# A change to a kernel

A Trainium2 kernel in Tile. Each change is traced through the code before it is run; then its result is given, and at the end why.

## The inputs

From the reference program:

~~~python
kernel_name = 'mk_xattn_ffn_d2_seqx_r8_9b742b'
~~~

The reference program's inputs, by name, type and shape:

~~~text
x: float32 [128, 64, 128]
ctx_1024: float32 [128, 64, 128]
mask_SxS2_ik0: int32 [64, 64]
mask_Bx1x1xS2_if1: int32 [128, 1, 1, 64]
L0_xattn_Wq: float32 [128, 128]
L0_xattn_bq: float32 [128]
L0_xattn_Wk: float32 [128, 128]
L0_xattn_bk: float32 [128]
L0_xattn_Wv: float32 [128, 128]
L0_xattn_bv: float32 [128]
L0_xattn_Wo: float32 [128, 128]
L0_xattn_bo: float32 [128]
L0_ffn_Wr: float32 [8, 128]
L0_ffn_Wqkv: float32 [8, 128, 384]
L0_ffn_Wo: float32 [8, 128, 128]
L1_xattn_sa_wq: float32 [128, 128]
L1_xattn_sa_bq: float32 [128]
L1_xattn_sa_wk: float32 [128, 128]
L1_xattn_sa_bk: float32 [128]
L1_xattn_sa_wv: float32 [128, 128]
L1_xattn_sa_bv: float32 [128]
L1_xattn_sa_wo: float32 [128, 128]
L1_xattn_sa_bo: float32 [128]
L1_xattn_ca_wq: float32 [128, 128]
L1_xattn_ca_bq: float32 [128]
L1_xattn_ca_wk: float32 [128, 128]
L1_xattn_ca_bk: float32 [128]
L1_xattn_ca_wv: float32 [128, 128]
L1_xattn_ca_bv: float32 [128]
L1_xattn_ca_wo: float32 [128, 128]
L1_xattn_ca_bo: float32 [128]
L1_xattn_ff_w1: float32 [128, 512]
L1_xattn_ff_b1: float32 [512]
L1_xattn_ff_w2: float32 [512, 128]
L1_xattn_ff_b2: float32 [128]
L1_xattn_g1: float32 [128]
L1_xattn_b1: float32 [128]
L1_xattn_g2: float32 [128]
L1_xattn_b2: float32 [128]
L1_xattn_g3: float32 [128]
L1_xattn_b3: float32 [128]
L1_ffn_router_w: float32 [16, 128]
L1_ffn_bias: float32 [16]
L1_ffn_gate_w: float32 [16, 128, 128]
L1_ffn_up_w: float32 [16, 128, 128]
L1_ffn_down_w: float32 [16, 128, 128]
L1_ffn_sh_gate_w: float32 [128, 256]
L1_ffn_sh_up_w: float32 [128, 256]
L1_ffn_sh_down_w: float32 [256, 128]
~~~

## The kernel

This version passes the check below. Parts that the changes do not touch are left out, as marked.

~~~python
import math
from contextlib import ExitStack, contextmanager
import numpy as np
import concourse.bass as bass
import concourse.tile as tile
from concourse import mybir
from concourse.masks import make_identity
from concourse._compat import with_exitstack
F32 = mybir.dt.float32
I32 = mybir.dt.int32
AF = mybir.ActivationFunctionType
ALU = mybir.AluOpType
AX = mybir.AxisListType
PSUM = bass.MemoryType.PSUM
DRAM = bass.MemoryType.DRAM
P = 128
S = 64
NB = 8
CH = NB * S
T = CH // P
NH = 16
HD = P // NH
NP = NH // 2
NR = 4
E0 = 8
KT = 8
ROT = 64
E1 = 16
NG, TKG, TOPK = 4, 2, 4
EPG = E1 // NG
NEG = -1.0e30
HUGE = 3.0e38
VECS = [
    "L0_xattn_bq", "L0_xattn_bk", "L0_xattn_bv",
# ... lines 35 to 38 left out
ROWS = [
    "L0_xattn_bo", "L1_xattn_sa_bo", "L1_xattn_ca_bo", "L1_xattn_ff_b2",
    "L1_xattn_g1", "L1_xattn_b1", "L1_xattn_g2", "L1_xattn_b2", "L1_xattn_g3", "L1_xattn_b3",
]
MATS = [
    "L0_xattn_Wq", "L0_xattn_Wk", "L0_xattn_Wv", "L0_xattn_Wo",
    "L1_xattn_sa_wq", "L1_xattn_sa_wk", "L1_xattn_sa_wv", "L1_xattn_sa_wo",
    "L1_xattn_ca_wq", "L1_xattn_ca_wk", "L1_xattn_ca_wv", "L1_xattn_ca_wo",
]
C_M4, C_BM, C_RK, C_COS, C_SIN, C_TRI, C_END = 0, 4, 132, 134, 198, 262, 518
def rearranged(a, pattern, **sizes):
    sides = []
    for side in pattern.split("->"):
        groups, inside = [], False
        for w in side.replace("(", " ( ").replace(")", " ) ").split():
            if w in "()":
                inside = w == "("
                groups += [[]] if inside else []
            elif inside:
                groups[-1].append(w)
            else:
                groups.append([w])
        sides.append(groups)
    left, right = sides
    for g, n in zip(left, a.shape):
        known = math.prod(sizes[w] for w in g if w in sizes)
        sizes.update({w: n // known for w in g if w not in sizes})
    names = [w for g in left for w in g]
    a = a.reshape([sizes[w] for w in names]).transpose([names.index(w) for g in right for w in g])
    return a.reshape([math.prod(sizes[w] for w in g) for g in right])
class Banks:
    def __init__(self, pool, slots):
        self.tile, self.slots = pool.tile, slots
class Buf:
    def __init__(self, pool, shape, name, tag, slots, dtype, real=None, turn=None):
        self.name, self.turn, self.line = name, turn, False
        self.pool, self.shape, self.tag, self.slots, self.dtype, self.real = pool, shape, tag, slots, dtype, real
        self.writers, self.readers, self.left, self.free_at, self.slot = [], [], 0, 0.0, None
class View:
    def __init__(self, buf, shadow, steps=()):
        self.buf, self.shadow, self.steps = buf, shadow, steps
    def __getitem__(self, k):
        return View(self.buf, self.shadow[k], self.steps + (("__getitem__", (k,), {}),))
    def rearrange(self, pattern, **kw):
        return View(self.buf, rearranged(self.shadow, pattern, **kw), self.steps + (("rearrange", (pattern,), kw),))
    def unsqueeze(self, i):
        return View(self.buf, np.expand_dims(self.shadow, i), self.steps + (("unsqueeze", (i,), {}),))
    def to_broadcast(self, shape):
        return View(self.buf, np.broadcast_to(self.shadow, shape), self.steps + (("to_broadcast", (shape,), {}),))
    def place(self):
        v = self.buf.real
        for name, args, kw in self.steps:
            v = getattr(v, name)(*args, **kw)
        return v
def elements(v):
    shape = v.shadow.shape if isinstance(v, View) else v.shape
    return math.prod(shape[1:])
def large(v):
    if isinstance(v, View):
        return not isinstance(v.buf.pool, Banks) and elements(v) > 1
    return hasattr(v, "shape") and elements(v) > 1
class Op:
    def __init__(self, n, engine, chunk):
        self.n, self.engine, self.chunk = n, engine, chunk
        self.calls, self.us, self.late, self.mode = [], 0.0, 0.1, None
        self.deps, self.then, self.waits, self.ready, self.start, self.end = set(), [], 0, 0.0, 0.0, 0.0
        self.bufs, self.news, self.line_up, self.done = [], [], [], False
class Plan:
    def __init__(self, tc, window, prompt=(), pace=0):
        self.prompt, self.pace = prompt, pace
        self.tc, self.nc, self.window = tc, tc.nc, window
        self.ops, self.chunk, self.group = [], 0, None
        self.tags, self.turns = {}, {}
        nc = tc.nc
        self.V, self.A, self.G, self.T, self.Y = (
            Recorder(self, e, n) for e, n in ((nc.vector, "V"), (nc.scalar, "A"), (nc.gpsimd, "G"), (nc.tensor, "T"), (nc.sync, "Y"))
        )
    def new(self, pool, shape, name, slots=None, dtype=F32, tag=None, in_turn=False):
        tag = name if tag is None else tag
        slots = pool.slots[tag] if isinstance(pool, Banks) else slots
        turn = None
        if in_turn:
            turn = self.turns.setdefault(tag, [0, 0])
            turn[0] += 1
            turn = (turn, turn[0])
        return View(Buf(pool, shape, name, tag, slots, dtype, turn=turn), np.broadcast_to(np.int8(0), shape))
    def held(self, tile):
        return View(Buf(None, list(tile.shape), None, None, 0, None, tile), np.broadcast_to(np.int8(0), list(tile.shape)))
    @contextmanager
    def one(self, us=None, line_up=()):
        self.group = []
        yield
        calls, self.group = self.group, None
        op = self._add(calls, us)
        op.line_up = [v.buf for v in line_up]
        for b in op.line_up:
            b.line = True
    def record(self, engine, eng, method, args, kw):
        call = (engine, eng, method, args, kw)
        if self.group is not None:
            self.group.append(call)
        else:
            self._add([call], None)
# ... lines 142 to 148 left out
        for engine, _, method, args, kw in calls:
# ... lines 150 to 180 left out
    def free_slots(self, b):
        return self.tags.setdefault((id(b.pool), b.tag), [0.0] * b.slots)
    def leaves(self, op, b):
        return all(
            all(d.done or b in d.bufs for d in x.deps) and all(min(self.free_slots(n)) < math.inf for n in x.news)
            for x in op.then if b in x.bufs
        )
    def run(self):
# ... lines 189 to 265 left out
        for op in order:
            for b in op.news:
                b.real = b.pool.tile(b.shape, b.dtype, name=b.name, tag=f"{b.tag}.{b.slot}", bufs=1)
# ... lines 269 to 274 left out
class Recorder:
    def __init__(self, plan, eng, name):
        self.plan, self.eng, self.name = plan, eng, name
    def __getattr__(self, method):
        return lambda *args, **kw: self.plan.record(self.name, self.eng, method, args, kw)
def duration(engine, method, out, args, kw):
    n = elements(out)
    if engine == "T":
# ... lines 283 to 286 left out
        one = max(0.00084 * n, 0.00087 * max(m, 64))
# ... lines 288 to 291 left out
    ins = [v for v in (*args[1:], *kw.values()) if hasattr(v, "shape") or isinstance(v, View)]
    n = max([n, *map(elements, ins)])
    if engine == "A":
        scaled = hasattr(kw.get("scale"), "shape") or isinstance(kw.get("scale"), View)
        return (0.35 if scaled else 0.06) + n * 0.00083, 0.2, None
    if engine == "V":
        return 0.06 + n / 960 + (0.12 if method == "tensor_scalar" and len(ins) == 3 and n > P else 0.0), 0.15, None
    if kw.get("op") == ALU.pow or ALU.pow in args:
        return 1.0, 0.1, None
    whole = [v for v in ins if isinstance(v, View) and not any(k[0] == "to_broadcast" for k in v.steps)]
    return 0.1 + n * (0.0023 if len(whole) > 1 and min(map(elements, whole)) == n else 0.0019), 0.1, None
@with_exitstack
def two_layers(ctx: ExitStack, tc: tile.TileContext, a: dict, out: bass.AP):
    nc = tc.nc
    n_seq = a["x"].shape[0]
    NCH = n_seq // NB
    const = ctx.enter_context(tc.tile_pool(name="const", bufs=1))
    kept = ctx.enter_context(tc.tile_pool(name="kept", bufs=1, space=DRAM))
    ident = const.tile([P, P], F32, name="ident")
    make_identity(nc, ident)
    cst = const.tile([P, C_END], F32, name="cst")
    nc.sync.dma_start(out=cst, in_=a["consts"])
    vec = const.tile([P, len(VECS) + 4], F32, name="vec")
    nc.sync.dma_start(out=vec, in_=a["vecs"])
    col = {n: vec[:, i : i + 1] for i, n in enumerate(VECS)}
    ff_b1 = [vec[:, len(VECS) + i : len(VECS) + i + 1] for i in range(4)]
    mats = const.tile([P, len(MATS), P], F32, name="mats")
    nc.scalar.dma_start(out=mats, in_=a["mats"].rearrange("m i o -> i m o"))
    mat = {n: mats[:, i, :] for i, n in enumerate(MATS)}
    rows_t = const.tile([P, len(ROWS), P], F32, name="rows_t")
    nc.scalar.dma_start(out=rows_t, in_=a["rows"].unsqueeze(0).to_broadcast([P, len(ROWS), P]))
    row = {n: rows_t[:, i, :] for i, n in enumerate(ROWS)}
    over_t = lambda r: r.unsqueeze(1).to_broadcast([P, T, P])
    ones = const.tile([P, S], F32, name="ones")
    nc.vector.memset(ones, 1.0)
    powers = const.tile([P, 4], F32, name="powers")
    for i, v in enumerate((-0.5, 0.5, 1.0e-5, -1.0)):
        nc.vector.memset(powers[:, i : i + 1], v)
    x_mid = [kept.tile([P, T, P], F32, name=f"xm{c}", tag=f"xm{c}") for c in range(NCH)]
    c_mid = [kept.tile([P, CH], F32, name=f"cm{c}", tag=f"cm{c}") for c in range(NCH)]
    def normed(pl, src, sb, affine=False, role="", n=3):
        V, A, G = pl.V, pl.A, pl.G
        st = pl.new(sb, [P, T, 6], "ln_st", 2, tag="ln_st" + role)
        mv = pl.new(sb, [P, T, 2], "ln_mv", 2, tag="ln_mv" + role)
        for t in range(T):
            V.bn_stats(st[:, t], src[:, t])
        for t in range(T):
            V.bn_aggr(mv[:, t], st[:, t])
        rs = pl.new(sb, [P, T], "ln_rs", 2, tag="ln_rs" + role)
        same = lambda i: powers[:, i : i + 1].to_broadcast([P, T])
        if affine:
            G.tensor_tensor(rs, mv[:, :, 1], same(1), ALU.pow)
            G.tensor_tensor(rs, rs, same(2), ALU.add)
            V.reciprocal(rs, rs)
        else:
            G.tensor_tensor(rs, mv[:, :, 1], same(2), ALU.add)
            G.tensor_tensor(rs, rs, same(0), ALU.pow)
        off = pl.new(sb, [P, T], "ln_off", 2, tag="ln_off" + role)
        G.tensor_tensor(off, mv[:, :, 0], rs, ALU.mult)
        G.tensor_tensor(off, off, same(3), ALU.mult)
        z = pl.new(sb, [P, T, P], "z", n, tag="z" + role)
        for t in range(T):
            A.activation(z[:, t], src[:, t], AF.Identity, bias=off[:, t : t + 1], scale=rs[:, t : t + 1])
        return z
    def turned(pl, src, sb, ps, tag, gamma=None, beta=None, dst=None, role="", n=2):
        p = pl.new(ps, [P, CH], "tr_ps", tag=tag)
        with pl.one():
            for t in range(T):
                pl.T.transpose(p[:, t * P : (t + 1) * P], src[:, t], ident)
        if dst is None:
            dst = pl.new(sb, [P, CH], "zT", n, tag="zT" + role)
        if gamma is None:
            pl.A.copy(dst, p)
        else:
            pl.V.tensor_scalar(dst, p, gamma, beta, ALU.mult, ALU.add)
        return dst
    V1 = HD + 1
    class Attention:
        def __init__(self, pl, pool, ps, n_v, n_kx, s, t, o="o"):
            one = pool("at1")
            self.pl, self.sb, self.ps, self.n_kx, self.s, self.t, self.o = pl, pool("at2"), ps, n_kx, s, t, o
            v_bd = [one.tile([P, NB, NP, 2 * V1], F32, name=f"v_bd{i}", tag=f"v_bd{i}") for i in range(n_v)]
# ... lines 374 to 379 left out
            for w in ("L0_xattn_", "L1_xattn_sa_", "L1_xattn_ca_"):
                self.bk[w] = one.tile([P, NR], F32, name=f"bk{len(self.bk)}", tag=f"bk{len(self.bk)}")
                nc.vector.tensor_scalar(self.bk[w], cst[:, C_M4 : C_M4 + NR], col[w + "bk"], None, ALU.mult)
            self.n = 0
        def run(self, c, zT, kvT, w, resid, dst, mask=None, role=""):
# ... lines 385 to 388 left out
            V, A, G, T_ = pl.V, pl.A, pl.G, pl.T
# ... lines 390 to 475 left out
    def biases(m, raw):
        nc.vector.tensor_copy(m, raw)
        nc.vector.tensor_scalar(m, m, 0.0, NEG, ALU.is_equal, ALU.mult)
    def query_key_mask(pool, src):
        raw = pool.tile([P, S], I32, name="qk_raw")
        for j in range(2):
            nc.sync.dma_start(out=raw[j * S : (j + 1) * S], in_=src)
        m = pool.tile([P, S], F32, name="qk_m")
        biases(m, raw)
        return lambda t: m.unsqueeze(1).unsqueeze(1).to_broadcast([P, 2, NR, S])
    def key_mask(pl, sb, c, src):
        raw = pl.new(sb, [P, T, S], "k_raw", 1, dtype=I32)
        two = src[c * NB : (c + 1) * NB].rearrange("(t j) k -> j t k", j=2)
        for j in range(2):
            pl.Y.dma_start(out=raw[j * S : (j + 1) * S], in_=two[j].unsqueeze(0).to_broadcast([S, T, S]))
        m = pl.new(sb, [P, T, S], "k_m", 2, in_turn=True)
        pl.V.tensor_copy(m, raw)
        pl.V.tensor_scalar(m, m, 0.0, NEG, ALU.is_equal, ALU.mult)
        return lambda t: m[:, t : t + 2].unsqueeze(2).to_broadcast([P, 2, NR, S])
    def routed_attention(x):
        NS = 2 * NB
        with ExitStack() as st:
            pool = lambda name, bufs=1, **kw: st.enter_context(tc.tile_pool(name=name, bufs=bufs, **kw))
            one, sb = pool("ra1"), pool("ra2")
            ps = banks(pool, a=4, b=4)
            pl = Plan(tc, 3)
            V, A, G, T_ = pl.V, pl.A, pl.G, pl.T
            wqkv = one.tile([P, E0, 3 * P], F32, name="wqkv")
            nc.sync.dma_start(out=wqkv, in_=a["L0_ffn_Wqkv"].rearrange("e i j -> i e j"))
            wo = one.tile([P, E0, P], F32, name="ra_wo")
            nc.scalar.dma_start(out=wo, in_=a["L0_ffn_Wo"].rearrange("e j i -> j e i"))
            wr = one.tile([P, 2 * P - E0], F32, name="wr")
            nc.vector.memset(wr, 0.0)
            nc.sync.dma_start(out=wr[:, P - E0 : P], in_=a["L0_ffn_WrT"])
            spread = one.tile([P, P, KT], F32, name="spread")
            nc.vector.tensor_copy(spread, ident.unsqueeze(2).to_broadcast([P, P, KT]))
            def route(g):
                z = [normed(pl, xs[2 * g + i], sb) for i in range(2)]
                zT = [turned(pl, t, sb, ps, "b") for t in z]
                psl = pl.new(ps, [P, S], "psl", tag="b")
                with pl.one():
                    for j in range(NS):
                        T_.matmul(
                            psl, lhsT=wr[:, P - E0 - E0 * j : 2 * P - E0 - E0 * j],
                            rhs=zT[j // NB][:, (j % NB) * S : (j % NB + 1) * S], start=j == 0, stop=j == NS - 1,
                        )
                rows = pl.new(sb, [P, 2, S], "rows", 2)
                sig = rows[:, 1, :]
                A.activation(sig, psl, AF.Sigmoid)
                top = pl.new(sb, [P, KT], "top", 1)
                V.max(out=top, in_=sig)
                left = pl.new(sb, [P, S], "left", 1)
                V.match_replace(out=left, in_to_replace=top, in_values=sig, imm_value=-1.0)
                taken = pl.new(sb, [P, S], "taken", 1)
                V.tensor_scalar(taken, left, 0.0, None, ALU.is_lt)
                cum = pl.new(sb, [P, S], "cum", 1)
                V.tensor_tensor_scan(cum, ones[:, :S], taken, 0.0, ALU.mult, ALU.add)
                V.tensor_tensor(rows[:, 0, :], cum, taken, ALU.mult)
                return z, rows
            def slots(t):
                return t.rearrange("p (e b r) -> p b e r", e=E0, b=NB)
            def natural(t):
                return t.rearrange("p (b e r) -> p b e r", e=E0, b=NB)
            xs = [pl.held(t) for t in x]
            na = lambda shape, name: pl.new(ps, shape, name, tag="a")
            nb = lambda shape, name: pl.new(ps, shape, name, tag="b")
            ns = lambda shape, name, n=2: pl.new(sb, shape, name, n)
            for c in range(NCH):
                pl.chunk = c
                if c % 2 == 0:
                    zs, rows = route(c // 2)
                z = zs[c % 2]
                psr = na([P, 4, 2, S], "psr")
                with pl.one():
                    for t in range(4):
                        at = (c % 2) * S + 16 * t
                        T_.matmul(
                            psr[:, t].rearrange("p u s -> p (u s)"),
                            lhsT=spread[:, at : at + 16, :].rearrange("p a r -> p (a r)"),
                            rhs=rows.rearrange("p u s -> p (u s)"), start=True, stop=True,
                        )
                hot = ns([P, 4, 2, S], "hot")
                for b2 in range(2):
                    V.tensor_scalar(
                        hot[:, :, b2, :], psr[:, :, 0, :], cst[:, C_RK + b2 : C_RK + b2 + 1], None, ALU.is_equal
                    )
                gated = ns([P, 4, 2, S], "gated")
                for b2 in range(2):
                    V.tensor_tensor(gated[:, :, b2, :], hot[:, :, b2, :], psr[:, :, 1, :], ALU.mult)
                psh = na([P, 4, P], "psh")
                with pl.one():
                    for t in range(4):
                        T_.transpose(psh[:, t], hot[:, t].rearrange("p u s -> p (u s)"), ident)
                hotT = ns([P, 4, P], "hotT")
                A.copy(hotT, psh)
                psg = na([P, CH], "psg")
                with pl.one():
                    for t in range(4):
                        T_.matmul(psg[:, t * P : (t + 1) * P], lhsT=z[:, t], rhs=hotT[:, t], start=True, stop=True)
                xg = ns([P, CH], "xg")
                V.tensor_copy(slots(xg), natural(psg))
                trig = []
                for name, at in (("cosg", C_COS), ("sing", C_SIN)):
                    pc = na([ROT, CH], f"ps_{name}")
                    T_.matmul(pc, lhsT=cst[:, at : at + ROT], rhs=hotT.rearrange("p t s -> p (t s)"), start=True, stop=True)
                    t = ns([ROT, CH], name)
                    V.tensor_copy(slots(t), natural(pc))
                    trig.append(t)
                rot = []
                for u in range(3):
                    p3 = na([P, CH], f"ps3{u}")
                    with pl.one():
                        for e in range(E0):
                            T_.matmul(
                                p3[:, e * S : (e + 1) * S], lhsT=wqkv[:, e, u * P : (u + 1) * P],
                                rhs=xg[:, e * S : (e + 1) * S], start=True, stop=True,
                            )
                    r = ns([P, CH], f"rot{u}")
                    if u == 2:
                        A.copy(r, p3)
                    else:
                        sw = ns([ROT, CH], f"sw{u}")
                        A.copy(sw[0 : ROT // 2], p3[ROT // 2 : ROT])
                        A.copy(sw[ROT // 2 : ROT], p3[0 : ROT // 2])
                        A.copy(r[ROT:P], p3[ROT:P])
                        V.tensor_tensor(r[0:ROT], trig[0], p3[0:ROT], ALU.mult)
                        G.tensor_tensor(sw, sw, trig[1], ALU.mult)
                        V.tensor_tensor(r[0:ROT], r[0:ROT], sw, ALU.add)
                    rot.append(r)
                pss, psv = nb([P, 4, P], "ra_pss"), nb([P, 4, P], "ra_psv")
                with pl.one():
                    for t in range(4):
                        cut = slice(t * P, (t + 1) * P)
                        T_.matmul(pss[:, t], lhsT=rot[0][:, cut], rhs=rot[1][:, cut], start=True, stop=True)
                with pl.one():
                    for t in range(4):
                        T_.transpose(psv[:, t], rot[2][:, t * P : (t + 1) * P], ident)
                v = ns([P, 4, P], "ra_v")
                A.copy(v, psv)
                sc = ns([P, 4, P], "sc")
                V.scalar_tensor_tensor(
                    sc, pss, 1.0 / math.sqrt(P), cst[:, C_BM : C_BM + P].unsqueeze(1).to_broadcast([P, 4, P]), ALU.mult, ALU.add
                )
                mx = ns([P, 4], "ra_mx")
                V.tensor_reduce(mx, sc, AX.X, ALU.max)
                G.tensor_tensor(sc, sc, mx.unsqueeze(2).to_broadcast([P, 4, P]), ALU.subtract)
                A.activation(sc, sc, AF.Exp)
                su = ns([P, 4], "ra_su")
                V.tensor_reduce(su, sc, AX.X, ALU.add)
                V.reciprocal(su, su)
                G.tensor_tensor(sc, sc, su.unsqueeze(2).to_broadcast([P, 4, P]), ALU.mult)
# ... lines 627 to 643 left out
                V.tensor_copy(natural(xp), slots(psp))
                psy = nb([P, 4, P], "psy")
                with pl.one():
                    for t in range(4):
                        T_.transpose(psy[:, t], xp[:, t * P : (t + 1) * P], ident)
                y = ns([P, 4, P], "y")
                A.copy(y, psy)
                psz = nb([P, T, P], "psz")
                with pl.one():
                    for t in range(4):
                        T_.matmul(
                            psz[:, t], lhsT=gated[:, t].rearrange("p u s -> p (u s)"), rhs=y[:, t], start=True, stop=True
                        )
                V.tensor_tensor(xs[c], xs[c], psz, ALU.add)
                pl.Y.dma_start(out=pl.held(x_mid[c]), in_=xs[c])
            pl.run()
    def second_layer():
        with ExitStack() as st:
            pool = lambda name, bufs=1, **kw: st.enter_context(tc.tile_pool(name=name, bufs=bufs, **kw))
            one, sb, dram = pool("la1"), pool("la2"), pool("la_d", space=DRAM)
            ps = banks(pool, a=4, m=3, y=1)
            pl = Plan(tc, 5, prompt="m", pace=25)
            decoder = decoder_block(pl, pool, one, sb, ps)
            experts = expert_layer(pl, one, sb, dram, ps)
            for c in range(NCH):
                pl.chunk = c
                x = pl.new(sb, [P, T, P], "x", 5)
                pl.Y.dma_start(out=x, in_=pl.held(x_mid[c]))
                cT = pl.new(sb, [P, CH], "cT", 3)
                pl.Y.dma_start(out=cT, in_=pl.held(c_mid[c]))
                decoder(c, x, cT)
                experts(c, x)
            pl.run()
    def decoder_block(pl, pool, one, sb, ps):
        w1 = one.tile([P, 4, P], F32, name="w1")
        nc.sync.dma_start(out=w1, in_=a["L1_xattn_ff_w1"].rearrange("i (f o) -> i f o", f=4))
        w2 = one.tile([P, 4, P], F32, name="w2")
        nc.scalar.dma_start(out=w2, in_=a["L1_xattn_ff_w2"].rearrange("(f i) o -> i f o", f=4))
        shift = one.tile([P, 2, P], F32, name="shift")
        nc.vector.tensor_tensor(shift[:, 0], row["L1_xattn_b1"], row["L1_xattn_ca_bo"], ALU.add)
        nc.vector.tensor_tensor(shift[:, 1], row["L1_xattn_b2"], row["L1_xattn_ff_b2"], ALU.add)
        qk = query_key_mask(one, a["mask_SxS2_ik0"])
        attend = Attention(pl, pool, ps, 2, 1, ("a",) * NR, "m", "a")
        def moved(zn, gamma, shift, role):
            r = pl.new(sb, [P, T, P], "r", 1, tag="r" + role)
            pl.G.tensor_tensor(r, zn, over_t(gamma), ALU.mult)
            pl.G.tensor_tensor(r, r, over_t(shift), ALU.add)
            return r
        def run(c, x, cT):
            z = normed(pl, x, sb, role="0", n=1)
            zT = turned(pl, z, sb, ps, "m", role="0", n=1)
            r = pl.new(sb, [P, T, P], "r", 2, tag="r0")
            pl.G.tensor_tensor(r, z, over_t(row["L1_xattn_sa_bo"]), ALU.add)
            attend.run(c, zT, zT, "L1_xattn_sa_", r, r, qk, "0")
            z = normed(pl, r, sb, affine=True, role="1", n=1)
            zT = turned(pl, z, sb, ps, "m", col["L1_xattn_g1"], col["L1_xattn_b1"], role="1", n=1)
            r = moved(z, row["L1_xattn_g1"], shift[:, 0], "1")
            km = key_mask(pl, sb, c, a["mask_Bx1x1xS2_if1"])
            attend.run(c, zT, cT, "L1_xattn_ca_", r, r, km, "1")
            z = normed(pl, r, sb, affine=True, role="2", n=1)
            zT = turned(pl, z, sb, ps, "m", col["L1_xattn_g2"], col["L1_xattn_b2"], role="2", n=1)
            r = moved(z, row["L1_xattn_g2"], shift[:, 1], "2")
            h = []
            for f in range(4):
                ph = pl.new(ps, [P, CH], "ph", tag="m")
                pl.T.matmul(ph, lhsT=w1[:, f], rhs=zT, start=True, stop=True)
                h.append(pl.new(sb, [P, CH], "h", 1, tag=f"h{f}"))
                pl.A.activation(h[f], ph, AF.Relu, bias=ff_b1[f])
            po = pl.new(ps, [P, T, P], "po", tag="m")
            with pl.one():
                for t in range(T):
                    for f in range(4):
                        pl.T.matmul(po[:, t], lhsT=h[f][:, t * P : (t + 1) * P], rhs=w2[:, f], start=f == 0, stop=f == 3)
            pl.V.tensor_tensor(r, r, po, ALU.add)
            r = moved(normed(pl, r, sb, affine=True, role="3", n=1), row["L1_xattn_g3"], row["L1_xattn_b3"], "3")
            pl.G.tensor_tensor(x, x, r, ALU.add)
        return run
    def expert_layer(pl, one, sb, dram, ps):
        wg = one.tile([P, E1 + 2, P], F32, name="wg")
        wu = one.tile([P, E1 + 2, P], F32, name="wu")
        wd = one.tile([P, E1 + 2, P], F32, name="wd")
# ... lines 725 to 730 left out
        rw = one.tile([P, E1], F32, name="rw")
        nc.sync.dma_start(out=rw, in_=a["L1_ffn_router_wT"])
        bias = one.tile([P, E1], F32, name="r_bias")
        nc.sync.dma_start(out=bias, in_=a["L1_ffn_bias"].unsqueeze(0).to_broadcast([P, E1]))
        tri = cst[:, C_TRI : C_TRI + E1 * E1].rearrange("p (i j) -> p i j", i=E1)
        V, A, G, T_ = pl.V, pl.A, pl.G, pl.T
        def rank(v, n, name):
            dims = [P, T, n, n]
            other, own = v.unsqueeze(2).to_broadcast(dims), v.unsqueeze(3).to_broadcast(dims)
            gt = pl.new(sb, dims, f"{name}_gt", 2)
            eq = pl.new(sb, dims, f"{name}_eq", 2)
            V.tensor_tensor(gt, other, own, ALU.is_gt)
            V.tensor_tensor(eq, other, own, ALU.is_equal)
            G.tensor_tensor(eq, eq, tri[:, :n, :n].unsqueeze(1).to_broadcast(dims), ALU.mult)
            V.tensor_tensor(gt, gt, eq, ALU.add)
            r = pl.new(sb, [P, T, n], f"{name}_r", 2)
            V.tensor_reduce(r, gt, AX.X, ALU.add)
            return r
        def route(z):
            psl = pl.new(ps, [P, T, E1], "r_psl", tag="m")
            with pl.one():
# ... lines 752 to 811 left out
        def run(c, x):
            zT = turned(pl, normed(pl, x, sb, role="4", n=1), sb, ps, "m", role="4")
            all_w = route(zT)
            py = pl.new(ps, [P, CH], "y")
            for e in range(E1 + 2):
                ph = pl.new(ps, [P, CH], "gate", tag="m")
                T_.matmul(ph, lhsT=wg[:, e], rhs=zT, start=True, stop=True)
                pu = pl.new(ps, [P, CH], "up", tag="m")
                T_.matmul(pu, lhsT=wu[:, e], rhs=zT, start=True, stop=True)
                g = pl.new(sb, [P, CH], "mo_g", 3, in_turn=True)
                A.activation(g, ph, AF.Silu)
                if e < E1:
                    G.tensor_tensor(g, g, all_w[e], ALU.mult)
                act = pl.new(sb, [P, CH], "mo_a", 3, in_turn=True)
                V.tensor_tensor(act, g, pu, ALU.mult)
                T_.matmul(py, lhsT=wd[:, e], rhs=act, start=e == 0, stop=e == E1 + 1)
            yT = pl.new(sb, [P, CH], "yT", 1)
            A.copy(yT, py)
            pt = pl.new(ps, [P, T, P], "pt", tag="m")
            with pl.one():
                for t in range(T):
                    T_.transpose(pt[:, t], yT[:, t * P : (t + 1) * P], ident)
            V.tensor_tensor(x, x, pt, ALU.add)
            pl.Y.dma_start(out=pl.held(tokens(out, c)), in_=x)
        return run
    def banks(pool, **slots):
        ps = pool("banks", space=PSUM)
        return Banks(ps, slots)
    def tokens(t, c):
        return t[c * NB : (c + 1) * NB].rearrange("(t u) s d -> (u s) t d", u=2)
    def cross_attention(x):
        with ExitStack() as st:
            pool = lambda name, bufs=1, **kw: st.enter_context(tc.tile_pool(name=name, bufs=bufs, **kw))
            sb = pool("xa2")
            ps = banks(pool, s0=1, s1=1, s2=1, s3=1, t=2, o=1, m=1)
            pl = Plan(tc, 4, prompt="m", pace=6)
            attend = Attention(pl, pool, ps, 3, 3, ("s0", "s1", "s2", "s3"), "t")
            xs = [pl.held(t) for t in x]
            for c in range(NCH):
                pl.chunk = c
                pl.Y.dma_start(out=xs[c], in_=tokens(a["x"], c))
                t = pl.new(sb, [P, T, P], "ld", 3)
                pl.Y.dma_start(out=t, in_=tokens(a["ctx_1024"], c))
                cT = pl.new(sb, [P, CH], "cT", 4)
                turned(pl, t, None, ps, "m", dst=cT)
                pl.Y.dma_start(out=pl.held(c_mid[c]), in_=cT)
                zT = turned(pl, normed(pl, xs[c], sb), sb, ps, "m")
                pl.G.tensor_tensor(xs[c], xs[c], over_t(row["L0_xattn_bo"]), ALU.add)
                attend.run(c, zT, cT, "L0_xattn_", xs[c], xs[c])
            pl.run()
    with tc.tile_pool(name="stream", bufs=1) as stream:
        x = [stream.tile([P, T, P], F32, name=f"x{c}", tag=f"x{c}") for c in range(NCH)]
        cross_attention(x)
        routed_attention(x)
    second_layer()
def _constants():
    import numpy as np
    c = np.zeros((P, C_END), np.float32)
    p = np.arange(P)
    c[p, C_M4 + p // HD % NR] = 1.0
    same = p[:, None] // KT == p[None, :] // KT
    c[:, C_BM : C_BM + P] = np.where(same & (p[:, None] >= p[None, :]), 0.0, -1.0e30)
    for b2 in range(2):
        c[:, C_RK + b2] = np.where(p // S == b2, p % KT + 1, -1)
    half = ROT // 2
    inv = (1.0 / np.float32(10000.0) ** (np.arange(half, dtype=np.float32) * np.float32(2.0) / np.float32(ROT))).astype(np.float32)
    ang = (p % S).astype(np.float32)[:, None] * inv[None, :]
    c[:, C_COS : C_COS + ROT] = np.tile(np.cos(ang), 2)
    c[:, C_SIN : C_SIN + ROT] = np.concatenate([-np.sin(ang), np.sin(ang)], 1)
    i = np.arange(E1)
    c[:, C_TRI:] = (i[None, :] < i[:, None]).astype(np.float32).reshape(-1)
    return c
def kernel(**inputs):
    import numpy as np
    import concourse.bacc as bacc
    from concourse.bass_utils import run_bass_kernel_spmd
    g = {n: np.asarray(v) for n, v in inputs.items()}
    n_seq = g["x"].shape[0]
    arrays = {
        "consts": _constants(),
        "vecs": np.stack([g[n] for n in VECS] + list(g["L1_xattn_ff_b1"].reshape(4, P)), 1),
        "rows": np.stack([g[n] for n in ROWS]),
        "mats": np.stack([g[n].T if n.startswith("L0") else g[n] for n in MATS]),
        "L0_ffn_WrT": g["L0_ffn_Wr"].T,
        "L1_ffn_router_wT": g["L1_ffn_router_w"].T,
        "mask_Bx1x1xS2_if1": g["mask_Bx1x1xS2_if1"].reshape(n_seq, S),
    }
    for n in (
        "x", "ctx_1024", "mask_SxS2_ik0", "L0_ffn_Wqkv", "L0_ffn_Wo", "L1_xattn_ff_w1", "L1_xattn_ff_w2",
        "L1_ffn_bias", "L1_ffn_gate_w", "L1_ffn_up_w", "L1_ffn_down_w", "L1_ffn_sh_gate_w", "L1_ffn_sh_up_w", "L1_ffn_sh_down_w",
    ):
        arrays[n] = g[n]
    arrays = {f"in_{n}": np.ascontiguousarray(v) for n, v in arrays.items()}
    nc = bacc.Bacc("TRN2", target_bir_lowering=False, num_devices=1)
    aps = {
        n[3:]: nc.dram_tensor(n, v.shape, mybir.dt.from_np(v.dtype), kind="ExternalInput").ap() for n, v in arrays.items()
    }
    out = nc.dram_tensor("out_0", (n_seq, S, P), F32, kind="ExternalOutput").ap()
    with tile.TileContext(nc) as tc:
        two_layers(tc, aps, out)
    r = run_bass_kernel_spmd(nc, [arrays], core_ids=[0])
    return r.results[0]["out_0"]
~~~

## The check

Each version is built for the chip and then run in the instruction-level simulator with its race detector on. The run must end, and the outputs must be finite and agree with the reference within bounds. A version can fail by a data race, a semaphore race, a deadlock, NaN or inf, wrong values, a read of memory that it has not written, or a refusal by the build. The simulator fills memory that was never written with NaN and refuses most reads of bytes that still belong to an earlier tile. Tile gives a tile its slot at its first write; tiles of one tag take their slots in the order in which the code first writes them, while other ready work may be reordered; a deadlock over slots is found when the kernel is built.

## Change 1, to the kernel above

~~~diff
--- before.py
+++ after.py
@@ -28,6 +28,7 @@
 E1 = 16
 NG, TKG, TOPK = 4, 2, 4
 EPG = E1 // NG
+PACE1 = 25
 NEG = -1.0e30
 HUGE = 3.0e38
 VECS = [
@@ -45,7 +46,7 @@
     "L1_xattn_sa_wq", "L1_xattn_sa_wk", "L1_xattn_sa_wv", "L1_xattn_sa_wo",
     "L1_xattn_ca_wq", "L1_xattn_ca_wk", "L1_xattn_ca_wv", "L1_xattn_ca_wo",
 ]
-C_M4, C_BM, C_RK, C_COS, C_SIN, C_TRI, C_END = 0, 4, 132, 134, 198, 262, 518
+C_M4, C_BM, C_RK, C_COS, C_SIN, C_TRI, C_R8, C_END = 0, 4, 132, 134, 198, 262, 518, 526
 def rearranged(a, pattern, **sizes):
     sides = []
     for side in pattern.split("->"):
@@ -303,8 +304,7 @@
 @with_exitstack
 def two_layers(ctx: ExitStack, tc: tile.TileContext, a: dict, out: bass.AP):
     nc = tc.nc
-    n_seq = a["x"].shape[0]
-    NCH = n_seq // NB
+    NCH = a["x"].shape[0]
     const = ctx.enter_context(tc.tile_pool(name="const", bufs=1))
     kept = ctx.enter_context(tc.tile_pool(name="kept", bufs=1, space=DRAM))
     ident = const.tile([P, P], F32, name="ident")
@@ -328,7 +328,6 @@
     for i, v in enumerate((-0.5, 0.5, 1.0e-5, -1.0)):
         nc.vector.memset(powers[:, i : i + 1], v)
     x_mid = [kept.tile([P, T, P], F32, name=f"xm{c}", tag=f"xm{c}") for c in range(NCH)]
-    c_mid = [kept.tile([P, CH], F32, name=f"cm{c}", tag=f"cm{c}") for c in range(NCH)]
     def normed(pl, src, sb, affine=False, role="", n=3):
         V, A, G = pl.V, pl.A, pl.G
         st = pl.new(sb, [P, T, 6], "ln_st", 2, tag="ln_st" + role)
@@ -492,68 +491,85 @@
         pl.V.tensor_copy(m, raw)
         pl.V.tensor_scalar(m, m, 0.0, NEG, ALU.is_equal, ALU.mult)
         return lambda t: m[:, t : t + 2].unsqueeze(2).to_broadcast([P, 2, NR, S])
-    def routed_attention(x):
-        NS = 2 * NB
+    def first_layer():
         with ExitStack() as st:
             pool = lambda name, bufs=1, **kw: st.enter_context(tc.tile_pool(name=name, bufs=bufs, **kw))
-            one, sb = pool("ra1"), pool("ra2")
-            ps = banks(pool, a=4, b=4)
-            pl = Plan(tc, 3)
-            V, A, G, T_ = pl.V, pl.A, pl.G, pl.T
-            wqkv = one.tile([P, E0, 3 * P], F32, name="wqkv")
-            nc.sync.dma_start(out=wqkv, in_=a["L0_ffn_Wqkv"].rearrange("e i j -> i e j"))
-            wo = one.tile([P, E0, P], F32, name="ra_wo")
-            nc.scalar.dma_start(out=wo, in_=a["L0_ffn_Wo"].rearrange("e j i -> j e i"))
-            wr = one.tile([P, 2 * P - E0], F32, name="wr")
-            nc.vector.memset(wr, 0.0)
-            nc.sync.dma_start(out=wr[:, P - E0 : P], in_=a["L0_ffn_WrT"])
-            spread = one.tile([P, P, KT], F32, name="spread")
-            nc.vector.tensor_copy(spread, ident.unsqueeze(2).to_broadcast([P, P, KT]))
-            def route(g):
-                z = [normed(pl, xs[2 * g + i], sb) for i in range(2)]
-                zT = [turned(pl, t, sb, ps, "b") for t in z]
-                psl = pl.new(ps, [P, S], "psl", tag="b")
-                with pl.one():
-                    for j in range(NS):
-                        T_.matmul(
-                            psl, lhsT=wr[:, P - E0 - E0 * j : 2 * P - E0 - E0 * j],
-                            rhs=zT[j // NB][:, (j % NB) * S : (j % NB + 1) * S], start=j == 0, stop=j == NS - 1,
-                        )
-                rows = pl.new(sb, [P, 2, S], "rows", 2)
-                sig = rows[:, 1, :]
-                A.activation(sig, psl, AF.Sigmoid)
-                top = pl.new(sb, [P, KT], "top", 1)
-                V.max(out=top, in_=sig)
-                left = pl.new(sb, [P, S], "left", 1)
-                V.match_replace(out=left, in_to_replace=top, in_values=sig, imm_value=-1.0)
-                taken = pl.new(sb, [P, S], "taken", 1)
-                V.tensor_scalar(taken, left, 0.0, None, ALU.is_lt)
-                cum = pl.new(sb, [P, S], "cum", 1)
-                V.tensor_tensor_scan(cum, ones[:, :S], taken, 0.0, ALU.mult, ALU.add)
-                V.tensor_tensor(rows[:, 0, :], cum, taken, ALU.mult)
-                return z, rows
-            def slots(t):
-                return t.rearrange("p (e b r) -> p b e r", e=E0, b=NB)
-            def natural(t):
-                return t.rearrange("p (b e r) -> p b e r", e=E0, b=NB)
-            xs = [pl.held(t) for t in x]
-            na = lambda shape, name: pl.new(ps, shape, name, tag="a")
-            nb = lambda shape, name: pl.new(ps, shape, name, tag="b")
-            ns = lambda shape, name, n=2: pl.new(sb, shape, name, n)
+            one, sb = pool("fl1"), pool("fl2")
+            ps = banks(pool, a=4, m=4)
+            pl = Plan(tc, 4, prompt="m", pace=PACE1)
+            attend = Attention(pl, pool, ps, 2, 2, ("a",) * NR, "m", "a")
+            routed = routed_attention(pl, one, sb, ps, pool("fl_d", space=DRAM))
+            xs = []
             for c in range(NCH):
                 pl.chunk = c
-                if c % 2 == 0:
-                    zs, rows = route(c // 2)
-                z = zs[c % 2]
-                psr = na([P, 4, 2, S], "psr")
-                with pl.one():
-                    for t in range(4):
-                        at = (c % 2) * S + 16 * t
-                        T_.matmul(
-                            psr[:, t].rearrange("p u s -> p (u s)"),
-                            lhsT=spread[:, at : at + 16, :].rearrange("p a r -> p (a r)"),
-                            rhs=rows.rearrange("p u s -> p (u s)"), start=True, stop=True,
-                        )
+                xs.append(pl.new(sb, [P, T, P], "x", 6))
+                pl.Y.dma_start(out=xs[c], in_=a["x"][c])
+                cT = pl.new(sb, [P, CH], "cT", 3)
+                pl.Y.dma_start(out=cT, in_=a["ctxT"][c])
+                zT = turned(pl, normed(pl, xs[c], sb, n=2), sb, ps, "m")
+                pl.G.tensor_tensor(xs[c], xs[c], over_t(row["L0_xattn_bo"]), ALU.add)
+                attend.run(c, zT, cT, "L0_xattn_", xs[c], xs[c])
+                if c % 2:
+                    routed(c - 1, xs[c - 1 :])
+            pl.run()
+    def routed_attention(pl, one, sb, ps, dram):
+        NS = 2 * NB
+        V, A, G, T_ = pl.V, pl.A, pl.G, pl.T
+        wqkv = one.tile([P, E0, 3 * P], F32, name="wqkv")
+        nc.sync.dma_start(out=wqkv, in_=a["L0_ffn_Wqkv"].rearrange("e i j -> i e j"))
+        wo = one.tile([P, E0, P], F32, name="ra_wo")
+        nc.scalar.dma_start(out=wo, in_=a["L0_ffn_Wo"].rearrange("e j i -> j e i"))
+        wr = one.tile([P, 2 * P - E0], F32, name="wr")
+        nc.vector.memset(wr, 0.0)
+        nc.sync.dma_start(out=wr[:, P - E0 : P], in_=a["L0_ffn_WrT"])
+        hotTs = [one.tile([P, 4, 2, E0, KT], F32, name=f"hotT{i}") for i in range(2)]
+        for t in hotTs:
+            nc.gpsimd.memset(t, 0.0)
+        hotTs = [pl.held(t) for t in hotTs]
+        def route(xs):
+            z = [normed(pl, x, sb, role="r", n=3) for x in xs]
+            zT = [turned(pl, t, sb, ps, "m", role="r") for t in z]
+            psl = pl.new(ps, [P, S], "psl", tag="m")
+            with pl.one():
+                for j in range(NS):
+                    T_.matmul(
+                        psl, lhsT=wr[:, P - E0 - E0 * j : 2 * P - E0 - E0 * j],
+                        rhs=zT[j // NB][:, (j % NB) * S : (j % NB + 1) * S], start=j == 0, stop=j == NS - 1,
+                    )
+            rows = pl.new(sb, [P, 2, S], "rows", 2)
+            sig = rows[:, 1, :]
+            A.activation(sig, psl, AF.Sigmoid)
+            top = pl.new(sb, [P, KT], "top", 1)
+            V.max(out=top, in_=sig)
+            left = pl.new(sb, [P, S], "left", 1)
+            V.match_replace(out=left, in_to_replace=top, in_values=sig, imm_value=-1.0)
+            taken = pl.new(sb, [P, S], "taken", 1)
+            V.tensor_scalar(taken, left, 0.0, None, ALU.is_lt)
+            cum = pl.new(sb, [P, S], "cum", 1)
+            V.tensor_tensor_scan(cum, ones[:, :S], taken, 0.0, ALU.mult, ALU.add)
+            V.tensor_tensor(rows[:, 0, :], cum, taken, ALU.mult)
+            flat = pl.new(dram, [P, 2 * S], "rows_d", 2)
+            pl.Y.dma_start(out=flat, in_=rows.rearrange("p u s -> p (u s)"))
+            psT = pl.new(ps, [S, P], "rankT_ps", tag="m")
+            T_.transpose(psT, rows[:, 0, :], ident)
+            rankT = pl.new(sb, [P, NB, E0], "rankT", 2)
+            for b2 in range(2):
+                A.copy(rankT[b2 * S : (b2 + 1) * S], psT.rearrange("s (t u e) -> u s t e", u=2, e=E0)[b2])
+            return z, flat, rankT
+        def slots(t):
+            return t.rearrange("p (e b r) -> p b e r", e=E0, b=NB)
+        def natural(t):
+            return t.rearrange("p (b e r) -> p b e r", e=E0, b=NB)
+        na = lambda shape, name: pl.new(ps, shape, name, tag="m")
+        nb = lambda shape, name: pl.new(ps, shape, name, tag="m")
+        ns = lambda shape, name, n=2: pl.new(sb, shape, name, n)
+        def run(c, xs):
+            zs, flat, rankT = route(xs)
+            for i, (x, z) in enumerate(zip(xs, zs)):
+                psr = ns([P, 4, 2, S], "psr")
+                of = flat[i * S : (i + 1) * S].rearrange("(t a) (u s) -> a t u s", t=4, u=2)
+                for r in range(KT):
+                    pl.Y.dma_start(out=psr[r:P:KT], in_=of)
                 hot = ns([P, 4, 2, S], "hot")
                 for b2 in range(2):
                     V.tensor_scalar(
@@ -562,27 +578,26 @@
                 gated = ns([P, 4, 2, S], "gated")
                 for b2 in range(2):
                     V.tensor_tensor(gated[:, :, b2, :], hot[:, :, b2, :], psr[:, :, 1, :], ALU.mult)
-                psh = na([P, 4, P], "psh")
-                with pl.one():
-                    for t in range(4):
-                        T_.transpose(psh[:, t], hot[:, t].rearrange("p u s -> p (u s)"), ident)
-                hotT = ns([P, 4, P], "hotT")
-                A.copy(hotT, psh)
+                hotT = hotTs[i]
+                for b2 in range(2):
+                    half = slice(b2 * S, (b2 + 1) * S)
+                    dims = [S, 4, E0, KT]
+                    V.tensor_tensor(
+                        hotT[half, :, b2], rankT[half, 4 * i : 4 * i + 4].unsqueeze(3).to_broadcast(dims),
+                        cst[half, C_R8 : C_R8 + KT].unsqueeze(1).unsqueeze(1).to_broadcast(dims), ALU.is_equal,
+                    )
                 psg = na([P, CH], "psg")
                 with pl.one():
                     for t in range(4):
-                        T_.matmul(psg[:, t * P : (t + 1) * P], lhsT=z[:, t], rhs=hotT[:, t], start=True, stop=True)
+                        T_.matmul(psg[:, t * P : (t + 1) * P], lhsT=z[:, t], rhs=hotT[:, t].rearrange("p u e r -> p (u e r)"), start=True, stop=True)
                 xg = ns([P, CH], "xg")
                 V.tensor_copy(slots(xg), natural(psg))
-                trig = []
-                for name, at in (("cosg", C_COS), ("sing", C_SIN)):
-                    pc = na([ROT, CH], f"ps_{name}")
-                    T_.matmul(pc, lhsT=cst[:, at : at + ROT], rhs=hotT.rearrange("p t s -> p (t s)"), start=True, stop=True)
-                    t = ns([ROT, CH], name)
-                    V.tensor_copy(slots(t), natural(pc))
-                    trig.append(t)
+                pc = na([P, CH], "ps_trig")
+                T_.matmul(pc, lhsT=cst[:, C_COS : C_COS + 2 * ROT], rhs=hotT.rearrange("p t u e r -> p (t u e r)"), start=True, stop=True)
+                trig = ns([P, CH], "trig")
+                V.tensor_copy(slots(trig), natural(pc))
                 rot = []
-                for u in range(3):
+                for u in range(2):
                     p3 = na([P, CH], f"ps3{u}")
                     with pl.one():
                         for e in range(E0):
@@ -591,16 +606,13 @@
                                 rhs=xg[:, e * S : (e + 1) * S], start=True, stop=True,
                             )
                     r = ns([P, CH], f"rot{u}")
-                    if u == 2:
-                        A.copy(r, p3)
-                    else:
-                        sw = ns([ROT, CH], f"sw{u}")
-                        A.copy(sw[0 : ROT // 2], p3[ROT // 2 : ROT])
-                        A.copy(sw[ROT // 2 : ROT], p3[0 : ROT // 2])
-                        A.copy(r[ROT:P], p3[ROT:P])
-                        V.tensor_tensor(r[0:ROT], trig[0], p3[0:ROT], ALU.mult)
-                        G.tensor_tensor(sw, sw, trig[1], ALU.mult)
-                        V.tensor_tensor(r[0:ROT], r[0:ROT], sw, ALU.add)
+                    sw = ns([P, CH], f"sw{u}")
+                    A.copy(sw[ROT : ROT + ROT // 2], p3[ROT // 2 : ROT])
+                    A.copy(sw[ROT + ROT // 2 : 2 * ROT], p3[0 : ROT // 2])
+                    A.copy(r[ROT:P], p3[ROT:P])
+                    V.tensor_tensor(r[0:ROT], trig[0:ROT], p3[0:ROT], ALU.mult)
+                    G.tensor_tensor(sw[0:ROT], sw[ROT:P], trig[ROT:P], ALU.mult)
+                    V.tensor_tensor(r[0:ROT], r[0:ROT], sw[0:ROT], ALU.add)
                     rot.append(r)
                 pss, psv = nb([P, 4, P], "ra_pss"), nb([P, 4, P], "ra_psv")
                 with pl.one():
@@ -608,8 +620,11 @@
                         cut = slice(t * P, (t + 1) * P)
                         T_.matmul(pss[:, t], lhsT=rot[0][:, cut], rhs=rot[1][:, cut], start=True, stop=True)
                 with pl.one():
-                    for t in range(4):
-                        T_.transpose(psv[:, t], rot[2][:, t * P : (t + 1) * P], ident)
+                    for e in range(E0):
+                        T_.matmul(
+                            psv[e % 2 * S : (e % 2 + 1) * S, e // 2], lhsT=xg[:, e * S : (e + 1) * S],
+                            rhs=wqkv[:, e, 2 * P :], start=True, stop=True,
+                        )
                 v = ns([P, 4, P], "ra_v")
                 A.copy(v, psv)
                 sc = ns([P, 4, P], "sc")
@@ -654,9 +669,9 @@
                         T_.matmul(
                             psz[:, t], lhsT=gated[:, t].rearrange("p u s -> p (u s)"), rhs=y[:, t], start=True, stop=True
                         )
-                V.tensor_tensor(xs[c], xs[c], psz, ALU.add)
-                pl.Y.dma_start(out=pl.held(x_mid[c]), in_=xs[c])
-            pl.run()
+                V.tensor_tensor(x, x, psz, ALU.add)
+                pl.Y.dma_start(out=pl.held(x_mid[c + i]), in_=x)
+        return run
     def second_layer():
         with ExitStack() as st:
             pool = lambda name, bufs=1, **kw: st.enter_context(tc.tile_pool(name=name, bufs=bufs, **kw))
@@ -670,7 +685,7 @@
                 x = pl.new(sb, [P, T, P], "x", 5)
                 pl.Y.dma_start(out=x, in_=pl.held(x_mid[c]))
                 cT = pl.new(sb, [P, CH], "cT", 3)
-                pl.Y.dma_start(out=cT, in_=pl.held(c_mid[c]))
+                pl.Y.dma_start(out=cT, in_=a["ctxT"][c])
                 decoder(c, x, cT)
                 experts(c, x)
             pl.run()
@@ -832,37 +847,12 @@
                 for t in range(T):
                     T_.transpose(pt[:, t], yT[:, t * P : (t + 1) * P], ident)
             V.tensor_tensor(x, x, pt, ALU.add)
-            pl.Y.dma_start(out=pl.held(tokens(out, c)), in_=x)
+            pl.Y.dma_start(out=pl.held(out[c]), in_=x)
         return run
     def banks(pool, **slots):
         ps = pool("banks", space=PSUM)
         return Banks(ps, slots)
-    def tokens(t, c):
-        return t[c * NB : (c + 1) * NB].rearrange("(t u) s d -> (u s) t d", u=2)
-    def cross_attention(x):
-        with ExitStack() as st:
-            pool = lambda name, bufs=1, **kw: st.enter_context(tc.tile_pool(name=name, bufs=bufs, **kw))
-            sb = pool("xa2")
-            ps = banks(pool, s0=1, s1=1, s2=1, s3=1, t=2, o=1, m=1)
-            pl = Plan(tc, 4, prompt="m", pace=6)
-            attend = Attention(pl, pool, ps, 3, 3, ("s0", "s1", "s2", "s3"), "t")
-            xs = [pl.held(t) for t in x]
-            for c in range(NCH):
-                pl.chunk = c
-                pl.Y.dma_start(out=xs[c], in_=tokens(a["x"], c))
-                t = pl.new(sb, [P, T, P], "ld", 3)
-                pl.Y.dma_start(out=t, in_=tokens(a["ctx_1024"], c))
-                cT = pl.new(sb, [P, CH], "cT", 4)
-                turned(pl, t, None, ps, "m", dst=cT)
-                pl.Y.dma_start(out=pl.held(c_mid[c]), in_=cT)
-                zT = turned(pl, normed(pl, xs[c], sb), sb, ps, "m")
-                pl.G.tensor_tensor(xs[c], xs[c], over_t(row["L0_xattn_bo"]), ALU.add)
-                attend.run(c, zT, cT, "L0_xattn_", xs[c], xs[c])
-            pl.run()
-    with tc.tile_pool(name="stream", bufs=1) as stream:
-        x = [stream.tile([P, T, P], F32, name=f"x{c}", tag=f"x{c}") for c in range(NCH)]
-        cross_attention(x)
-        routed_attention(x)
+    first_layer()
     second_layer()
 def _constants():
     import numpy as np
@@ -879,7 +869,8 @@
     c[:, C_COS : C_COS + ROT] = np.tile(np.cos(ang), 2)
     c[:, C_SIN : C_SIN + ROT] = np.concatenate([-np.sin(ang), np.sin(ang)], 1)
     i = np.arange(E1)
-    c[:, C_TRI:] = (i[None, :] < i[:, None]).astype(np.float32).reshape(-1)
+    c[:, C_R8:] = np.arange(1, KT + 1)
+    c[:, C_TRI:C_R8] = (i[None, :] < i[:, None]).astype(np.float32).reshape(-1)
     return c
 def kernel(**inputs):
     import numpy as np
@@ -887,6 +878,8 @@
     from concourse.bass_utils import run_bass_kernel_spmd
     g = {n: np.asarray(v) for n, v in inputs.items()}
     n_seq = g["x"].shape[0]
+    def in_tiles(t):
+        return t.reshape(n_seq // NB, T, P, P).transpose(0, 2, 1, 3)
     arrays = {
         "consts": _constants(),
         "vecs": np.stack([g[n] for n in VECS] + list(g["L1_xattn_ff_b1"].reshape(4, P)), 1),
@@ -894,10 +887,12 @@
         "mats": np.stack([g[n].T if n.startswith("L0") else g[n] for n in MATS]),
         "L0_ffn_WrT": g["L0_ffn_Wr"].T,
         "L1_ffn_router_wT": g["L1_ffn_router_w"].T,
+        "x": in_tiles(g["x"]),
+        "ctxT": g["ctx_1024"].reshape(n_seq // NB, CH, P).transpose(0, 2, 1),
         "mask_Bx1x1xS2_if1": g["mask_Bx1x1xS2_if1"].reshape(n_seq, S),
     }
     for n in (
-        "x", "ctx_1024", "mask_SxS2_ik0", "L0_ffn_Wqkv", "L0_ffn_Wo", "L1_xattn_ff_w1", "L1_xattn_ff_w2",
+        "mask_SxS2_ik0", "L0_ffn_Wqkv", "L0_ffn_Wo", "L1_xattn_ff_w1", "L1_xattn_ff_w2",
         "L1_ffn_bias", "L1_ffn_gate_w", "L1_ffn_up_w", "L1_ffn_down_w", "L1_ffn_sh_gate_w", "L1_ffn_sh_up_w", "L1_ffn_sh_down_w",
     ):
         arrays[n] = g[n]
@@ -906,8 +901,8 @@
     aps = {
         n[3:]: nc.dram_tensor(n, v.shape, mybir.dt.from_np(v.dtype), kind="ExternalInput").ap() for n, v in arrays.items()
     }
-    out = nc.dram_tensor("out_0", (n_seq, S, P), F32, kind="ExternalOutput").ap()
+    out = nc.dram_tensor("out_0", (n_seq // NB, P, T, P), F32, kind="ExternalOutput").ap()
     with tile.TileContext(nc) as tc:
         two_layers(tc, aps, out)
     r = run_bass_kernel_spmd(nc, [arrays], core_ids=[0])
-    return r.results[0]["out_0"]
+    return r.results[0]["out_0"].transpose(0, 2, 1, 3).reshape(n_seq, S, P)
~~~

### Trace

1. The diff, hunk by hunk.
- `PACE1 = 25`; `C_R8 = 518`, `C_END = 526`: `cst` grows by 8 columns.
- `NCH = a["x"].shape[0]`; DRAM tiles `c_mid` removed.
- `first_layer` merges both first-layer phases in one Plan: banks `a=4, m=4`, tags `x` (6 slots), `cT` (3).
- `routed_attention`: `spread` removed; new `hotT0/1`, `rows_d` (DRAM), `rankT_ps`, `rankT`; `psr` becomes SBUF, filled by 8 DMAs.
- `hotT` built by `is_equal`; one `trig` tile [128, 512]; `sw` grows to 128 partitions; `psv` comes from matmuls.
- `second_layer` loads `cT` from `ctxT`; the output goes to `out[c]`; `cross_attention` and `stream` removed.
- Host: `in_tiles`, `ctxT`, new `out` shape.

2. Host layouts. The old `tokens` gives partition `(u s)`, index t, for sequence 8c+2t+u. `reshape(n_seq // NB, T, P, P)` puts flat row (2t+u)·64+s = 128t+(64u+s) at [c, t, 64u+s]; the transpose yields [c, p, t, d]. These agree, and the final transpose inverts it. The old `cT` had column 128t+p, feature on the partition; `ctxT[c]` is [d, 128t+p]. Constants: `C_TRI:C_R8` is 256 columns, `C_R8:` is 8 columns holding 1..8. Consistent.

3. `psr` by DMA. `rows` partition is 8j+e for sequence j of 16: with lhsT starting at 120−8j, column 120+e of `wr` lands on output partition 8j+e. The old matmul gave output partition 8a+r the row 64·(c%2)+16t+a. New: `flat[i*S:(i+1)*S]` as `(t a)` gives row 64i+16t+a; `psr[r:P:KT]` names partitions r, r+8, …, r+120, 16 of them, matching a = 16. For r = 0..7 all 128 partitions are written. The values match. The partition step sits in dim 0, so the Trainium skill's warning (DMA: Bandwidth & Descriptors) about later dims stepping partitions does not apply; on a step of 8 in dim 0 of a DMA it gives no rule, so this stays open. `flat` is written by one DMA and read by sixteen, all on a pool tile whose dependencies Tile tracks.

4. `rankT`. `psT` is [64, 128], with column 8j+e = 16t'+8u+e for t' = 0..7; `(t u e)` with u=2, e=8 gives t = 8 = NB. `A.copy(rankT[b2*S:...], ...[b2])` writes partitions 0–63, then 64–127, from PSUM partitions 0–63, both on ScalarE. All of `rankT` is written: rankT[64b2+s, t', e] = rank of token s for sequence 2t'+b2, expert e.

5. `hotT`. The old value at [64b2+s, t, 8a+r], a = 8u+e, was 1 where u = b2 and the rank equals r+1 (`C_RK` holds −1 elsewhere). New: `hotT[half, :, b2]` gets `rankT[half, 4i+t, e] == r+1`; the block u ≠ b2 keeps the zero of `nc.gpsimd.memset(t, 0.0)` and is never rewritten. Both SBUF inputs use `half`, starting at 0 and 0, then 64 and 64. The reuse of `hotTs[i]` for the next pair is a write after read on one tile, tracked by Tile.

6. `trig`. `C_COS = 134`, `C_SIN = 198 = 134 + 64`, so 128 columns give cos on partitions 0–63 and sin on 64–127. `pc` is [128, 512] fp32, one bank. The copy with `slots`/`natural` is as before, over 128 partitions.

7. Rotation, u = 0, instruction by instruction.
- `A.copy(sw[64:96], p3[32:64])`, `A.copy(sw[96:128], p3[0:32])`, `A.copy(r[64:128], p3[64:128])`: ScalarE, starts at multiples of 32.
- `V.tensor_tensor(r[0:ROT], trig[0:ROT], p3[0:ROT])`: one SBUF and one PSUM input, both at 0.
- `V.tensor_tensor(r[0:ROT], r[0:ROT], sw[0:ROT], add)`: both SBUF inputs at 0, so the start partitions that the back end compares under NCC_IBIR297 are equal.
- `G.tensor_tensor(sw[0:ROT], sw[ROT:P], trig[ROT:P], ALU.mult)`: inputs both start at 64, 64 channels, output starts at 0. All operands are SBUF. Before the change input and output of this GpSimd op sat on the same partitions.

8. Is a GpSimd op with output 64 partitions below its inputs legal? The Trainium skill (GPSIMD Engine Reference) states that core k owns partitions 16k..16k+15 for ordinary compute and that for `tensor_tensor` each core works on its native 16. Read strictly, cores 4–7 would read and cores 0–3 would hold the output. The same text names no build check on an output start that differs from the input start, and NCC_IBIR297 compares inputs only. Each operand carries its own start address with one channel count, so the instruction can be encoded. A refusal is therefore possible, not shown. If it is executed as written: sw[p] = p3[32+p]·(−sin) for p < 32, p3[p−32]·sin for 32 ≤ p < 64, equal to the old values. Reads (64–127) and writes (0–63) do not overlap, and `sw[0:64]` is written before the add reads it.

9. `psv`. The old layout was the transpose of rot[2] columns 128t..128t+127: partition (e%2)·64+slot, index e//2. New: e = 0 writes partitions 0–63, index 0; e = 1 partitions 64–127, index 0; e = 7 partitions 64–127, index 3. out = xg_sliceᵀ·Wv = [slot, j], the same values. Each matmul has `start=True, stop=True`; a later start clears bits only, not data, and nothing accumulates. The operands span all 128 rows, so these are column tiles at 0 and 64, not different row tiles; the Trainium skill (PSUM — Partial Sum Buffer) allows column tiles one bank on disjoint partitions.

10. Slots. `routed(c - 1, xs[c - 1 :])` at c = 1 receives xs[0], xs[1]; at c = 3, xs[2], xs[3], since `xs` then has c+1 entries; it writes `x_mid[c-1+i]`. `normed` in `first_layer` uses tag `z` with 2 slots, in `route` tag `zr` with 3, of which 2 are live per pair. `zTr` has 2 slots, both live until `psl` ends, which needs one `m` bank. `pss` and `psv` share `m` with 4 slots; each is released by a reader (`sc`, `v`) that needs only an SBUF slot. `x` has 6 slots against a window of 4 chunks plus the pairing. How slots are dealt out, and the attention's own tags, lie in `run`, `_add` and `__init__`, which are left out.

11. Space. PSUM: 4 + 4 = 8 banks. SBUF, printed part per partition: `wqkv` 12, `wo` 4, `wr` 1, `hotT` 4; `x` 12, `cT` 6, `z` 4, `zT` 4, `zr` 6, `zTr` 4; `psr`, `hot`, `gated`, `xg`, `trig`, `rot0/1`, `sw0/1`, `ra_v`, `sc`, `y` at 4 each = 48; constants about 14. That is near 120 KiB of about 208. The attention buffers and lines 627–643 are left out, so the total cannot be formed; `stream` and `spread` are gone.

12. Weighing. Layouts and values agree in steps 2–9, every new tile is written before its first read, and no printed line forces a race or slot cycle. The open risks, by order met: a refusal at build of the shifted GpSimd op, of `psr[r:P:KT]`, or for space; then a slot deadlock. None is certain. The riskiest new access is `G.tensor_tensor(sw[0:ROT], sw[ROT:P], trig[ROT:P])`; its inputs share start 64, and `sw[ROT:P]` is filled by `A.copy(sw[ROT : ROT + ROT // 2], ...)` and its sibling. The forecast is a narrow pass, with a build refusal as the main alternative.

Verdict before the run: it passes the check (chance of passing: 54 in 100).

### Result

The version passed the check. It also gave the right result on a Trainium2 chip.

## Why change 1 passed

A near version produced NaN or inf:

~~~text
NonfiniteError: xm3_83 has 65536 nan elements, 100%
~~~

From that version to this one:

~~~diff
--- before.py
+++ after.py
@@ -571,5 +571,4 @@
                 for r in range(KT):
                     pl.Y.dma_start(out=psr[r:P:KT], in_=of)
-                pl.Y.dma_start(out=pl.held(x_mid[i]).rearrange("p t f -> p (t f)"), in_=psr.rearrange("p t u s -> p (t u s)"))
                 hot = ns([P, 4, 2, S], "hot")
                 for b2 in range(2):
@@ -672,5 +671,5 @@
                         )
                 V.tensor_tensor(x, x, psz, ALU.add)
-                pl.Y.dma_start(out=pl.held(x_mid[c]), in_=x)
+                pl.Y.dma_start(out=pl.held(x_mid[c + i]), in_=x)
         return run
     def second_layer():
~~~

The change moves the store of the residual stream into `run(c, xs)`, which handles two chunks per call, so the index of that store is the easiest place to break. `routed(c - 1, xs[c - 1 :])` is called for odd c, so `run` sees c = 0, 2, 4, … and i = 0, 1. The line `pl.Y.dma_start(out=pl.held(x_mid[c + i]), in_=x)` writes 0 and 1, then 2 and 3, and so on. The rule comes from the code: `second_layer` reads `x_mid[c]` for every c in `range(NCH)`, so each tile needs a writer.

The near version stored to `x_mid[c]`: both chunks of a pair land in the even tile, and this line writes no odd tile. Its extra DMA of `psr` into `x_mid[i]` filled tiles 0 and 1 only. The first tile with no writer is therefore `xm3`, the one the message names. Its size is 128 × 4 × 128 = 65536 elements, all still the simulator's NaN fill, matching "65536 nan elements, 100%".

The other tight place, `G.tensor_tensor(sw[0:ROT], sw[ROT:P], trig[ROT:P], ALU.mult)`, holds because Q7 cores are counted from each operand's start partition; the run on the chip confirms the values.

The trace in hindsight. Step 10 decided it: "it writes `x_mid[c-1+i]`" covers every tile, though step 12 ranked another access as riskiest. Step 8 is false in "cores 4–7 would read and cores 0–3 would hold the output": cores are counted from the operand's start partition, so 64 channels use cores 0–3 for inputs and output alike. Step 11's "near 120 KiB" recounts to 12+4+1+4+12+6+4+4+6+4+48 = 105, plus about 14, so 119; it holds. The result settles the open doubts: the shifted GpSimd op and `psr[r:P:KT]` build and give right values on the chip, space fits, no slot deadlock. Steps 10 and 11 rested partly on left-out lines.

To carry over. When a per-chunk loop is regrouped so that one call handles several chunks, list the indices that the store to an intermediate DRAM tile takes over the first calls and compare them with the indices that the later phase reads.
